# A change to a kernel

A Trainium2 kernel in Tile for eight cores. Each change is traced through the code before it is run; then its result is given, and at the end why.

## The inputs

From the reference program:

~~~python
kernel_name = 'mk_seq_preln_d1_jaxref_r4_335a24'
~~~

The reference program's inputs, by name, type and shape, before any split over the cores:

~~~text
L0_attn_x: bfloat16 [8, 1024, 256]
L0_attn_ln_g: bfloat16 [256]
L0_attn_ln_b: bfloat16 [256]
L0_attn_W_in: bfloat16 [1024, 256]
L0_attn_conv_w: bfloat16 [512, 4]
L0_attn_conv_b: bfloat16 [512]
L0_attn_W_xp: bfloat16 [48, 512]
L0_attn_W_dt: bfloat16 [512, 16]
L0_attn_b_dt: bfloat16 [512]
L0_attn_A_log: bfloat16 [512, 16]
L0_attn_D: bfloat16 [512]
L0_attn_W_out: bfloat16 [256, 512]
L0_ffn_router_w: bfloat16 [256, 8]
L0_ffn_router_b: bfloat16 [8]
L0_ffn_we_gate: bfloat16 [8, 256, 256]
L0_ffn_we_up: bfloat16 [8, 256, 256]
L0_ffn_we_down: bfloat16 [8, 256, 256]
~~~

## The kernel

This version passes the check below.

~~~python
from contextlib import ExitStack
from concourse import bass, masks, mybir
BF = mybir.dt.bfloat16
F32 = mybir.dt.float32
FH = mybir.dt.float16
U32 = mybir.dt.uint32
I32 = mybir.dt.int32
ALU = mybir.AluOpType
AF = mybir.ActivationFunctionType
ET = mybir.EngineType
EPS = 1e-5
CHUNKS = [(0, 256), (256, 512), (768, 256)]
NDA = 8
WARM = 7
LIMIT = {"S": 2.0, "G": 3.5, "T": 3.0}
RELEASE = "release"
class Meter:
    def __init__(self):
        self.t = {"V": 0.0, "S": 0.0, "G": 0.0, "T": 0.0}
        self.act = None
    def backlog(self, e):
        return self.t[e] - self.t["V"]
    def settle(self):
        for e in "SGT":
            self.t[e] = max(self.t[e], self.t["V"] - 0.3)
    def cost(self, e, op, args, kw):
        out = args[0] if args else kw["out"]
        shape = list(out.shape)
        n = 1
        for d in shape[1:]:
            n *= d
        if e == "S":
            c = 0.19 + n / 1200.0
            f = kw.get("func", args[2] if len(args) > 2 and op == "activation" else None)
            kind = {AF.Silu: "silu", AF.Softplus: "softplus", AF.Exp: "exp"}.get(f)
            if kind and kind != self.act:
                self.act = kind
                c += 1.28
            return c
        if e == "G":
            return 0.06 + n * 0.00198
        if e == "T":
            return 0.02 + n * 0.00055 * (4 if args[1].dtype == F32 else 1)
        if op == "tensor_tensor_scan":
            return 0.07 + n * 0.00209
        slow = any(getattr(a, "dtype", None) == F32 and len(getattr(a, "shape", ())) > 1 and a.shape[-1] > 1 for a in args)
        return 0.07 + n * (0.00104 if slow else 0.00052)
class Metered:
    def __init__(self, eng, key, meter):
        self.eng, self.key, self.meter = eng, key, meter
    def __getattr__(self, op):
        f = getattr(self.eng, op)
        if op in ("dma_start",) or not callable(f):
            return f
        def call(*args, **kw):
            self.meter.t[self.key] += self.meter.cost(self.key, op, args, kw)
            return f(*args, **kw)
        return call
def input_shard_spec():
    return {"L0_attn_x": (("core_a", "core_b", "hbm"), None, None)}
def kernel(tc, ins, outs):
    nc = tc.nc
    mt = Meter()
    V, S, G, T_ = (Metered(e, k, mt) for e, k in ((nc.vector, "V"), (nc.scalar, "S"), (nc.gpsimd, "G"), (nc.tensor, "T")))
    SY = nc.sync
    x_d = ins["L0_attn_x"]
    out = outs[0]
    NCH = len(CHUNKS)
    with ExitStack() as es:
        cst = es.enter_context(tc.sbuf_pool(name="cst", bufs=1))
        ch = es.enter_context(tc.sbuf_pool(name="ch", bufs=1))
        wk = es.enter_context(tc.sbuf_pool(name="wk", bufs=2))
        drp = es.enter_context(tc.tile_pool(name="drp", bufs=2, space=bass.MemoryType.DRAM))
        pb = es.enter_context(tc.psum_pool(name="pb", bufs=2))
        py = es.enter_context(tc.psum_pool(name="py", bufs=1))
        pf = es.enter_context(tc.psum_pool(name="pf", bufs=2))
        pk = es.enter_context(tc.psum_pool(name="pk", bufs=2))
        pa = es.enter_context(tc.psum_pool(name="pa", bufs=1))
        es.enter_context(tc.manual_schedule(engines={ET.Activation, ET.PE, ET.DVE, ET.Pool}))
        def ct(ci, shape, dt_, name, m=2):
            return ch.tile(shape, dt_, name=name, tag=f"{name}_{ci % m}", bufs=1)
        xt = cst.tile([128, 8, 256], BF, name="xt")
        xv = x_d[0, :, :].rearrange("(b p) d -> p b d", p=128)
        nb0 = CHUNKS[0][1] // 128
        SY.dma_start(out=xt[:, 0:nb0, :], in_=xv[:, 0:nb0, :])
        w_in = ch.tile([128, 8, 256], BF, name="w_in", tag="ev")
        wiv = ins["L0_attn_W_in"][:, :].rearrange("(a p) d -> p a d", p=128)
        cw = cst.tile([128, 4, 4], BF, name="cw")
        S.dma_start(out=cw[:], in_=ins["L0_attn_conv_w"][:, :].rearrange("(a p) k -> p a k", p=128))
        S.dma_start(out=w_in[:, 0:4, :], in_=wiv[:, 0:4, :])
        def colload(name, key, n):
            t = cst.tile([128, n], BF, name=name)
            SY.dma_start(out=t[:], in_=ins[key][:].rearrange("(a p) -> p a", p=128))
            return t
        lng_b = colload("lng_b", "L0_attn_ln_g", 2)
        lnb_b = colload("lnb_b", "L0_attn_ln_b", 2)
        cb_b = colload("cb_b", "L0_attn_conv_b", 4)
        S.dma_start(out=w_in[:, 4:8, :], in_=wiv[:, 4:8, :])
        wxp = cst.tile([48, 512], BF, name="wxp")
        SY.dma_start(out=wxp[:], in_=ins["L0_attn_W_xp"][:, :])
        wdt = cst.tile([128, 4, 16], BF, name="wdt")
        S.dma_start(out=wdt[:], in_=ins["L0_attn_W_dt"][:, :].rearrange("(a p) r -> p a r", p=128))
        alog = cst.tile([128, 4, 16], BF, name="alog")
        S.dma_start(out=alog[:], in_=ins["L0_attn_A_log"][:, :].rearrange("(a p) r -> p a r", p=128))
        bdt_b = colload("bdt_b", "L0_attn_b_dt", 4)
        Dp_b = colload("Dp_b", "L0_attn_D", 4)
        SY.dma_start(out=xt[:, nb0:8, :], in_=xv[:, nb0:8, :])
        w_out = ch.tile([128, 2, 512], BF, name="w_out", tag="x2n")
        SY.dma_start(out=w_out[:], in_=ins["L0_attn_W_out"][:, :].rearrange("(a p) e -> p a e", p=128))
        rw = cst.tile([128, 2, 8], BF, name="rw")
        SY.dma_start(out=rw[:], in_=ins["L0_ffn_router_w"][:, :].rearrange("(a p) e -> p a e", p=128))
        rb = cst.tile([128, 8], BF, name="rb")
        SY.dma_start(out=rb[:], in_=ins["L0_ffn_router_b"][:].unsqueeze(0).broadcast_to([128, 8]))
        wg = cst.tile([128, 8, 2, 256], BF, name="wg")
        wu = cst.tile([128, 8, 2, 256], BF, name="wu")
        wd = cst.tile([128, 8, 2, 256], BF, name="wd")
        idb = cst.tile([128, 128], BF, name="idb")
        masks.make_identity(nc, idb[:])
        mhalf = cst.tile([128, 8], F32, name="mhalf")
        V.memset(mhalf[:], -0.5)
        ebase = cst.tile([128, 64], F32, name="ebase")
        V.memset(ebase[:], 2.718281828459045)
        scr = cst.tile([128, 1], F32, name="scr")
        S.activation(scr[:], mhalf[:, 0:1], AF.Silu)
        stt = cst.tile([128, 8, 6], F32, name="stt")
        mvt = cst.tile([128, 8, 2], F32, name="mvt")
        smt = cst.tile([128, 7, 8], F32, name="smt")
        idh = cst.tile([128, 128], FH, name="idh")
        idf = cst.tile([128, 128], F32, name="idf")
        mk = cst.tile([128, 128, 2], FH, name="mk")
        sel = cst.tile([8, 8, 128], FH, name="sel")
        iota8 = cst.tile([128, 8], F32, name="iota8")
        rbf = cst.tile([128, 8], F32, name="rbf")
        rwf = cst.tile([128, 2, 8], F32, name="rwf")
        woT = cst.tile([128, 4, 256], BF, name="woT")
        wu4 = cst.tile([128, 2, 4, 4, 128], FH, name="wu4")
        wxT = cst.tile([128, 4, 48], BF, name="wxT")
        wdT = cst.tile([16, 512], BF, name="wdT")
        wzT = cst.tile([128, 2, 512], BF, name="wzT")
        dgD = cst.tile([128, 4, 128], BF, name="dgD")
        nA = cst.tile([128, 4, 16], F32, name="nA")
        cols = cst.tile([128, 16], F32, name="cols")
        lng, lnb, cb, bdt, Dp = cols[:, 0:2], cols[:, 2:4], cols[:, 4:8], cols[:, 8:12], cols[:, 12:16]
        cwf = cst.tile([128, 4, 4], F32, name="cwf")
        hst = cst.tile([128, 2, 4, 16], F32, name="hst")
        carry = set()
        wc = cst.tile([128, 2, 4, 16], F32, name="wc")
        wcb = cst.tile([128, 2, 4, 16], BF, name="wcb")
        def rsq(o, i, n):
            t = ch.tile([128, n], F32, name="rsqt", bufs=2)
            V.tensor_scalar(t[:], i, EPS, None, ALU.add)
            G.tensor_tensor(o, t[:], mhalf[:, 0:n], ALU.pow)
        def stats(bs, be):
            n = be - bs
            for b in range(bs, be):
                V.bn_stats(stt[:, b, :], xt[:, b, :])
            for b in range(bs, be):
                V.bn_aggr(mvt[:, b, :], stt[:, b, :])
            m, v = mvt[:, bs:be, 0], mvt[:, bs:be, 1]
            r1, q, g, sc, r1p, nmr, nms = (smt[:, i, bs:be] for i in range(7))
            rsq(r1, v, n)
            yield
            V.tensor_tensor(q, v, r1, ALU.mult)
            V.tensor_tensor(q, q, r1, ALU.mult)
            rsq(g, q, n)
            yield
            V.tensor_tensor(sc, r1, g, ALU.mult)
            V.tensor_scalar(r1p, r1, 1.0, None, ALU.add)
            V.scalar_tensor_tensor(nmr, m, -1.0, r1, ALU.mult, ALU.mult)
            V.scalar_tensor_tensor(nms, m, -1.0, sc, ALU.mult, ALU.mult)
        state = {}
        def vg():
            return G if mt.backlog("G") < 1.0 else V
        def evac():
            return S.copy if mt.backlog("S") < 0.4 else V.tensor_copy
        rr = [0]
        def pft(shape, dt_):
            return pf.tile(shape, dt_, name="pft")
        def pkt(shape, dt_):
            return pk.tile(shape, dt_, name="pkt")
        def any_t(shape, dt_):
            rr[0] += 1
            return (pft if rr[0] % 2 else pkt)(shape, dt_)
        def dgw_make(a, eng):
            t = wk.tile([128, 4, 128], BF, name="dgw", tag="hc", bufs=5)
            for k in range(4):
                if eng is S:
                    S.activation(t[:, k, :], idb[:], AF.Copy, scale=cwf[:, a, k : k + 1])
                else:
                    eng.tensor_scalar(t[:, k, :], idb[:], cwf[:, a, k : k + 1], None, ALU.mult)
            return t
        def wfold(a, dgw):
            for kd in range(2):
                p = any_t([128, 512], F32)
                T_.matmul(p[:], w_in[:, a, kd * 128 : (kd + 1) * 128], dgw[:], start=True, stop=True)
                dst = wu4[:, kd, a, :, :]
                if kd == 0:
                    S.copy(dst, p[:].rearrange("p (k e) -> p k e", k=4))
                else:
                    V.tensor_copy(dst, p[:].rearrange("p (k e) -> p k e", k=4))
        def prep_x():
            V.tensor_copy(cb, cb_b[:])
            p = any_t([128, 4, 48], BF)
            for a in range(4):
                T_.transpose(p[:, a, :], wxp[:, a * 128 : (a + 1) * 128], idb[0:48, 0:48])
            V.tensor_copy(wxT[:], p[:])
            p = any_t([16, 512], BF)
            for a in range(4):
                T_.transpose(p[:, a * 128 : (a + 1) * 128], wdt[:, a, :], idb[:])
            V.tensor_copy(wdT[:], p[:])
            V.tensor_copy(bdt, bdt_b[:])
        def prep_z():
            for kd in range(2):
                p = any_t([128, 512], BF)
                for a in range(4):
                    T_.transpose(p[:, a * 128 : (a + 1) * 128], w_in[:, 4 + a, kd * 128 : (kd + 1) * 128], idb[:])
                V.tensor_copy(wzT[:, kd, :], p[:])
        def prep_g():
            G.tensor_copy(mk[:], idb[:].unsqueeze(2).broadcast_to([128, 128, 2]))
            G.tensor_copy(nA[:], alog[:])
            G.tensor_tensor(nA[:].rearrange("p a n -> p (a n)"), ebase[:], nA[:].rearrange("p a n -> p (a n)"), ALU.pow)
            G.tensor_scalar(nA[:], nA[:], -1.0, None, ALU.mult)
            G.tensor_copy(Dp, Dp_b[:])
            for a in range(4):
                G.tensor_scalar(dgD[:, a, :], idb[:], Dp[:, a : a + 1], None, ALU.mult)
        def prep_late():
            for t, k in ((wg, "L0_ffn_we_gate"), (wu, "L0_ffn_we_up"), (wd, "L0_ffn_we_down")):
                SY.dma_start(out=t[:], in_=ins[k][:, :, :].rearrange("e (a p) f -> p e a f", p=128))
            yield
            for hh in range(2):
                p = pft([128, 4, 128], BF)
                for a in range(4):
                    T_.transpose(p[:, a, :], w_out[:, hh, a * 128 : (a + 1) * 128], idb[:])
                yield
                S.copy(woT[:, :, hh * 128 : (hh + 1) * 128], p[:])
                yield
            masks.make_identity(nc, idf[:])
            i8 = cst.tile([128, 8], I32, name="iota8i")
            G.iota(i8[:], pattern=[[1, 8]], base=0, channel_multiplier=0)
            yield
            V.tensor_copy(iota8[:], i8[:])
            V.tensor_copy(rbf[:], rb[:])
            V.tensor_copy(rwf[:], rw[:])
            V.tensor_copy(sel[:], idb[0:8, 0:8].unsqueeze(2).broadcast_to([8, 8, 128]))
            yield
        def front(ci, pro=False):
            t0, T = CHUNKS[ci]
            nb = T // 128
            b0 = t0 // 128
            ptile = any_t if pro else pft
            xh = ch.tile([128, nb, 256], FH, name="xh")
            res = ct(ci, [128, nb, 256], FH, "res", 3)
            xn = ct(ci, [128, 2, T + 3], FH, "xn")
            state[ci, "xn"], state[ci, "res"] = xn, res
            if ci == 0:
                V.memset(xn[:, :, 0:3], 0.0)
            else:
                po = state[ci - 1, "xn"]
                pT = CHUNKS[ci - 1][1]
                V.tensor_copy(xn[:, :, 0:3], po[:, :, pT : pT + 3])
            def affine(o, i, mul, add, V_args):
                if not pro and mt.backlog("S") < 0.5:
                    S.activation(o, i, AF.Identity, scale=mul, bias=add)
                else:
                    V.tensor_scalar(o, i, *V_args)
            for b in range(nb):
                k = b0 + b
                m_, s_, nm = mvt[:, k, 0:1], smt[:, 3, k : k + 1], smt[:, 6, k : k + 1]
                affine(xh[:, b, :], xt[:, k, :], s_, nm, (m_, s_, ALU.subtract, ALU.mult))
            yield
            ps = []
            for kd in range(2):
                p = ptile([128, T], FH)
                ps.append(p)
                for b in range(nb):
                    T_.transpose(p[:, b * 128 : (b + 1) * 128], xh[:, b, kd * 128 : (kd + 1) * 128], idh[:])
                if not pro:
                    yield
            for kd in range(2):
                S.activation(xn[:, kd, 3:], ps[kd][:], AF.Identity, scale=lng[:, kd : kd + 1], bias=lnb[:, kd : kd + 1])
            yield
            for b in range(nb):
                k = b0 + b
                r_, nm = smt[:, 4, k : k + 1], smt[:, 5, k : k + 1]
                affine(res[:, b, :], xt[:, k, :], r_, nm, (r_, nm, ALU.mult, ALU.add))
            uc = ct(ci, [128, 4, T], FH, "uc")
            sz = ct(ci, [128, 4, T], BF, "sz", 3)
            state[ci, "uc"], state[ci, "sz"] = uc, sz
            pend = {}
            def umm(a):
                p = pend[a] = ptile([128, T], F32)
                for i, (kd, k) in enumerate([(kd, k) for kd in range(2) for k in range(4)]):
                    T_.matmul(p[:], wu4[:, kd, a, k, :], xn[:, kd, k : k + T], start=i == 0, stop=i == 7)
            def zmm(a):
                p = pend[4 + a] = ptile([128, T], F32)
                for kd in range(2):
                    T_.matmul(p[:], wzT[:, kd, a * 128 : (a + 1) * 128], xn[:, kd, 3 : 3 + T], start=kd == 0, stop=kd == 1)
            Bt = ct(ci, [128, nb, 16], FH, "Bt")
            dh = ch.tile([16, T], BF, name="dh")
            dl = ch.tile([16, T], BF, name="dl")
            dt = ct(ci, [128, 4, T], F32, "dt")
            dtu = {}
            Bd = ct(ci, [128, nb, 8, 128, 2], FH, "Bd")
            dT = ct(ci, [128, 4, T], BF, "dT")
            Cb = ct(ci, [128, 16, T], FH, "Cb")
            state[ci, "Bd"], state[ci, "dT"], state[ci, "Cb"] = Bd, dT, Cb
            ev = V.tensor_copy if pro else (lambda o, i: evac()(o, i))
            def usilu(a):
                S.activation(uc[:, a, :], pend[a][:], AF.Silu, bias=cb[:, a : a + 1])
            def zsilu(a):
                S.activation(sz[:, a, :], pend[4 + a][:], AF.Silu)
            def xpB():
                p = pend["B"] = ptile([128, nb, 16], F32)
                for b in range(nb):
                    for a in range(4):
                        T_.matmul(p[:, b, :], uc[:, a, b * 128 : (b + 1) * 128], wxT[:, a, 16:32], start=a == 0, stop=a == 3)
            def xpd():
                p = pend["d"] = ptile([16, T], F32)
                for a in range(4):
                    T_.matmul(p[:], wxT[:, a, 0:16], uc[:, a, :], start=a == 0, stop=a == 3)
            def xpC():
                p = pend["C"] = ptile([16, T], F32)
                for a in range(4):
                    T_.matmul(p[:], wxT[:, a, 32:48], uc[:, a, :], start=a == 0, stop=a == 3)
            def dhl():
                ev(dh[:], pend["d"][:])
                V.tensor_tensor(dl[:], pend["d"][:], dh[:], ALU.subtract)
            def Cout():
                C = ch.tile([16, T], FH, name="C", tag="xh")
                ev(C[:], pend["C"][:])
                Cd = drp.tile([16, T], FH, name="Cd")
                SY.dma_start(out=Cd[:], in_=C[:])
                for g4 in range(4):
                    SY.dma_start(
                        out=Cb[:, 4 * g4 : 4 * g4 + 4, :],
                        in_=Cd[4 * g4 : 4 * g4 + 4, :].unsqueeze(0).broadcast_to([128, 4, T]),
                    )
            def dmm(a):
                p = pend["t", a] = ptile([128, T], F32)
                T_.matmul(p[:], wdT[:, a * 128 : (a + 1) * 128], dh[:], start=True, stop=False)
                T_.matmul(p[:], wdT[:, a * 128 : (a + 1) * 128], dl[:], start=False, stop=True)
            def splus(a):
                S.activation(dt[:, a, :], pend["t", a][:], AF.Softplus, bias=bdt[:, a : a + 1])
            def Bdiag(b, h, eng):
                eng.tensor_tensor(
                    Bd[:, b, 4 * h : 4 * h + 4],
                    mk[:].unsqueeze(1).broadcast_to([128, 4, 128, 2]),
                    Bt[:, b, 8 * h : 8 * h + 8].rearrange("p (g j) -> p g j", j=2).unsqueeze(2).broadcast_to([128, 4, 128, 2]),
                    ALU.mult,
                )
            def dtumul(a, eng):
                dtu[a] = ch.tile([128, T], BF, name="dtu", bufs=2)
                eng.tensor_tensor(dtu[a][:], dt[:, a, :], uc[:, a, :], ALU.mult)
                eng.memset(dt[:, a, 0:1], 1e30)
                state[ci, "dt"] = dt
                state[ci, "dta"] = a
            def wmul():
                G.tensor_tensor(wc[:, ci % 2], nA[:], dt[:, :, 0:1].broadcast_to([128, 4, 16]), ALU.mult)
            def wexp():
                S.activation(wc[:, ci % 2], wc[:, ci % 2], AF.Exp)
                state[ci, "w"] = 3
            def dtT(a):
                p = pend["T", a] = ptile([128, T], BF)
                for b in range(nb):
                    T_.transpose(p[:, b * 128 : (b + 1) * 128], dtu[a][:, b * 128 : (b + 1) * 128], idb[:])
            def dTev(a):
                S.copy(dT[:, a, :], pend["T", a][:])
                state[ci, "ready"] = a
            if pro:
                umm(0)
                umm(1)
                usilu(0)
                umm(2)
                usilu(1)
                umm(3)
                yield
                usilu(2)
                usilu(3)
                xpd()
                dhl()
                xpB()
                S.copy(Bt[:], pend["B"][:])
                zmm(0)
                zmm(1)
                zsilu(0)
                zsilu(1)
                zmm(2)
                zmm(3)
                zsilu(2)
                zsilu(3)
                for b in range(nb):
                    Bdiag(b, 0, V)
                dmm(0)
                dmm(1)
                splus(0)
                dmm(2)
                splus(1)
                dmm(3)
                splus(2)
                dtumul(0, V)
                splus(3)
                dtT(0)
                dtumul(1, V)
                xpC()
                dTev(0)
                yield
                Cout()
                for a in range(1, 4):
                    dtT(a)
                    if a == 1:
                        for b in range(nb):
                            Bdiag(b, 1, V)
                    if a < 3:
                        dtumul(a + 1, V)
                    yield
                    dTev(a)
                return
            umm(0)
            yield
            umm(1)
            yield
            yield "silu"
            for a in range(4):
                usilu(a)
                if a < 2:
                    umm(a + 2)
                else:
                    zmm(a - 2)
                yield
            zsilu(0)
            xpd()
            yield
            zsilu(1)
            zmm(2)
            yield
            dhl()
            zmm(3)
            yield
            zsilu(2)
            zsilu(3)
            yield RELEASE
            xpB()
            yield
            ev(Bt[:], pend["B"][:])
            xpC()
            yield
            Cout()
            yield
            for b in range(nb):
                for h in range(2):
                    Bdiag(b, h, vg())
                    yield
            dmm(0)
            dmm(1)
            yield
            yield "softplus"
            for a in range(4):
                splus(a)
                if a < 2:
                    dmm(a + 2)
                yield
            yield RELEASE
            wmul()
            dtumul(0, vg())
            yield
            dtumul(1, vg())
            yield
            yield "exp"
            wexp()
            yield RELEASE
            for a in range(4):
                dtT(a)
                yield
                dTev(a)
                if a < 2:
                    dtumul(a + 2, vg())
                yield
        def back(ci, o, U, tail=None, alt=False, pt=None):
            t0, T = CHUNKS[ci]
            res, yg = state[ci, "res"], state[ci, "sz"]
            nb = U // 128
            NE = 256 // U
            tg = {"xTf": "x2n"}
            if alt:
                tg = {"x2n": "dT_1", "xTf": "dT_1", "wb": "Bd_1", "sg": "Cb_1", "x2": "uc_1", "xTb": "xn_1"}
            def bt(shape, dt_, name, bufs=1):
                if name in tg:
                    return ch.tile(shape, dt_, name=name, tag=tg[name], bufs=1)
                if alt and name != "ob":
                    return ch.tile(shape, dt_, name=f"{name}_alt")
                return ch.tile(shape, dt_, name=name, bufs=bufs)
            x2 = bt([128, nb, 256], F32, "x2")
            st = bt([128, nb, 6], F32, "st2")
            mv = bt([128, nb, 2], F32, "mv2")
            r2 = bt([128, nb], F32, "r2")
            x2n = bt([128, nb, 256], F32, "x2n")
            ptile = pt or pkt
            p = ptile([128, nb, 256], F32)
            for b in range(nb):
                for a in range(4):
                    T_.matmul(p[:, b, :], yg[:, a, o + b * 128 : o + (b + 1) * 128], woT[:, a, :], start=a == 0, stop=False)
                T_.matmul(p[:, b, :], idh[:], res[:, o // 128 + b, :], start=False, stop=True)
            yield
            if tail is None:
                yield
                yield
                evac()(x2[:], p[:])
            else:
                V.tensor_copy(x2[:], p[:])
            for b in range(nb):
                V.bn_stats(st[:, b, :], x2[:, b, :])
            for b in range(nb):
                V.bn_aggr(mv[:, b, :], st[:, b, :])
            rsq(r2[:], mv[:, :, 1], nb)
            yield
            yield
            yield
            nm2 = bt([128, nb], F32, "nm2")
            on_act = tail is None and mt.backlog("S") < 0.5
            if on_act:
                V.scalar_tensor_tensor(nm2[:], mv[:, :, 0], -1.0, r2[:], ALU.mult, ALU.mult)
            for b in range(nb):
                if on_act:
                    S.activation(x2n[:, b, :], x2[:, b, :], AF.Identity, scale=r2[:, b : b + 1], bias=nm2[:, b : b + 1])
                else:
                    V.tensor_scalar(x2n[:, b, :], x2[:, b, :], mv[:, b, 0:1], r2[:, b : b + 1], ALU.subtract, ALU.mult)
            yield
            xTf = bt([128, 2, U], F32, "xTf")
            xTb = bt([128, 2, U], BF, "xTb")
            p = ptile([128, 2, U], F32)
            for kd in range(2):
                for b in range(nb):
                    T_.transpose(p[:, kd, b * 128 : (b + 1) * 128], x2n[:, b, kd * 128 : (kd + 1) * 128], idf[:])
            yield
            (evac() if tail is None else V.tensor_copy)(xTb[:], p[:])
            S.copy(xTf[:], p[:])
            yield
            sg = bt([128, 8, 2, U], BF, "sg")
            def gu(w, e0):
                p = ptile([128, NE, 2, U], F32)
                for e in range(NE):
                    for f in range(2):
                        for kd in range(2):
                            T_.matmul(p[:, e, f, :], w[:, e0 + e, kd, f * 128 : (f + 1) * 128], xTb[:, kd, :], start=kd == 0, stop=kd == 1)
                return p
            L = bt([128, nb, 8], F32, "L")
            m8 = bt([128, nb, 8], F32, "m8")
            i8 = bt([128, nb, 8], U32, "i8")
            i8f = bt([128, nb, 2], F32, "i8f")
            w12 = bt([128, nb, 3], F32, "w12")
            w8 = bt([128, 2, nb, 8], F32, "w8")
            wT = bt([8, U], FH, "wT")
            wb = bt([128, 8, U], FH, "wb")
            def router():
                p = ptile([128, nb, 8], F32)
                for b in range(nb):
                    for kd in range(2):
                        T_.matmul(p[:, b, :], xTf[:, kd, b * 128 : (b + 1) * 128], rwf[:, kd, :], start=kd == 0, stop=kd == 1)
                yield
                V.tensor_tensor(L[:], p[:], rbf[:].unsqueeze(1).broadcast_to([128, nb, 8]), ALU.add)
                for b in range(nb):
                    V.max(m8[:, b, :], L[:, b, :])
                V.tensor_tensor(w12[:, :, 2:3], m8[:, :, 1:2], m8[:, :, 0:1], ALU.subtract)
                G.tensor_tensor(w12[:, :, 2], ebase[:, 0:nb], w12[:, :, 2], ALU.pow)
                for b in range(nb):
                    V.max_index(i8[:, b, :], m8[:, b, :], L[:, b, :])
                V.tensor_copy(i8f[:], i8[:, :, 0:2])
                yield
                yield
                yield
                V.tensor_scalar(w12[:, :, 0:1], w12[:, :, 2:3], 1.0, None, ALU.add)
                V.reciprocal(w12[:, :, 0:1], w12[:, :, 0:1])
                V.tensor_tensor(w12[:, :, 1:2], w12[:, :, 2:3], w12[:, :, 0:1], ALU.mult)
                for b in range(nb):
                    for i in range(2):
                        WE.tensor_scalar(w8[:, i, b, :], iota8[:], i8f[:, b, i : i + 1], w12[:, b, i : i + 1], ALU.is_equal, ALU.mult)
                WE.tensor_tensor(w8[:, 0], w8[:, 0], w8[:, 1], ALU.add)
                yield
                p = ptile([8, U], F32)
                for b in range(nb):
                    T_.transpose(p[:, b * 128 : (b + 1) * 128], w8[:, 0, b, :], idf[:])
                yield
                (evac() if tail is None else V.tensor_copy)(wT[:], p[:])
                if tail is None:
                    wd_ = drp.tile([8, U], FH, name="wd_")
                    SY.dma_start(out=wd_[:], in_=wT[:])
                    SY.dma_start(out=wb[:], in_=wd_[:].unsqueeze(0).broadcast_to([128, 8, U]))
                    return
                yield
                for e0 in range(0, 8, 512 // U):
                    p = ptile([128, 512 // U, U], F32)
                    for j in range(512 // U):
                        T_.matmul(p[:, j, :], sel[:, e0 + j, :], wT[:], start=True, stop=True)
                    yield
                    V.tensor_copy(wb[:, e0 : e0 + 512 // U, :], p[:])
            nE = 8 // NE
            WE = G if tail is None else V
            rt = router()
            pg = [gu(wg, 0)]
            next(rt)
            yield
            next(rt)
            pg.append(gu(wg, NE))
            yield
            yield "silu"
            for i in range(nE):
                S.activation(sg[:, i * NE : (i + 1) * NE], pg[i][:], AF.Silu)
                if i + 2 < nE:
                    pg.append(gu(wg, (i + 2) * NE))
                if next(rt, "end") == "end":
                    rt = iter(())
                yield
            yield RELEASE
            for _ in rt:
                yield
            while state.get("acc") and tail is None:
                yield
            state["acc"] = True
            acc = pa.tile([128, nb, 256], F32, name="acc") if tail != 1 else pb.tile([128, nb, 256], F32, name="bp")
            def sgw(i):
                e0 = i * NE
                (vg() if tail is None else V).tensor_tensor(
                    sg[:, e0 : e0 + NE], sg[:, e0 : e0 + NE], wb[:, e0 : e0 + NE, :].unsqueeze(2).broadcast_to([128, NE, 2, U]), ALU.mult
                )
            def down(e0, aw):
                for e in range(NE):
                    for b in range(nb):
                        for f in range(2):
                            T_.matmul(
                                acc[:, b, :],
                                aw[:, e, f, b * 128 : (b + 1) * 128],
                                wd[:, e0 + e, f, :],
                                start=e0 + e == 0 and b == 0 and f == 0,
                                stop=e0 + e == 7 and f == 1,
                                skip_group_check=True,
                            )
            if tail is None:
                for _ in range(4):
                    yield
                sgw(0)
                yield
                sgw(1)
                yield
                sgw(2)
            else:
                sgw(0)
                sgw(1)
                sgw(2)
            pu = [gu(wu, 0)]
            yield
            paw = None
            for i in range(nE):
                e0 = i * NE
                if i + 1 < nE:
                    pu.append(gu(wu, e0 + NE))
                aw = wk.tile([128, NE, 2, U], BF, name="aw", bufs=2)
                if tail is None and mt.backlog("S") < 0.5:
                    us = wk.tile([128, NE, 2, U], BF, name="us", bufs=1)
                    S.copy(us[:], pu[i][:])
                    V.tensor_tensor(aw[:], us[:], sg[:, e0 : e0 + NE], ALU.mult)
                else:
                    V.tensor_tensor(aw[:], pu[i][:], sg[:, e0 : e0 + NE], ALU.mult)
                if i + 3 < nE:
                    sgw(i + 3)
                if paw:
                    down(*paw)
                paw = (e0, aw)
                yield
            down(*paw)
            yield
            yield
            ob = bt([128, nb * 256], BF, "ob", 2)
            V.tensor_tensor(ob[:], acc[:].rearrange("p b d -> p (b d)"), x2[:].rearrange("p b d -> p (b d)"), ALU.add)
            state["acc"] = False
            if tail is None:
                send([(t0 + o, U, ob)])
            else:
                state["ob", tail] = (t0 + o, U, ob)
            yield
        def send(parts):
            evs = []
            for i, (t, U, ob) in enumerate(parts):
                evs.append(ch.tile([128, 8, U * 2], BF, name="ev", tag="Bd_0" if i else "ev"))
            with tc.collective(replica_groups=[list(range(8))], shared_outs=[e[:] for e in evs], sems=len(parts)) as cc:
                for e, sem, (t, U, ob) in zip(evs, cc.sems, parts):
                    cc.remote_dma_broadcast_einops(e[:], ob[:], remote_sem=sem, repeat="R p f -> S p R f")
                for e, sem in zip(evs, cc.sems):
                    cc.wait_inc(sem, 16, acquire=[e[:]])
            for e, (t, U, ob) in zip(evs, parts):
                for b in range(U // 128):
                    SY.dma_start(
                        out=out[:, t + b * 128 : t + (b + 1) * 128, :].rearrange("r p d -> p r d"),
                        in_=e[:, :, b * 256 : (b + 1) * 256],
                    )
        seq = [(ci, a, n) for ci in range(NCH) for a in range(4) for n in range(16)]
        NS = len(seq)
        dA_t, bp_t, hh_t, hc_t, y_t = {}, {}, {}, {}, {}
        done = {}
        emitted, bpe, ymp, yep = [0], [0], [0], [0]
        def exp_to(s):
            while emitted[0] <= min(s, NS - 1):
                e = emitted[0]
                ci, a, n = seq[e]
                if state.get((ci, "dta"), -1) < a:
                    return
                T = CHUNKS[ci][1]
                k = 512 // T
                if n % k == 0:
                    dA_t["cur"] = wk.tile([128, k, T], F32, name="dA", bufs=NDA)
                t = dA_t["cur"]
                S.activation(t[:, n % k, :], state[ci, "dt"][:, a, :], AF.Exp, scale=nA[:, a, n : n + 1])
                dA_t[e] = t
                done[e] = mt.t["S"]
                emitted[0] += 1
        def bp_to(s):
            while bpe[0] <= min(s, NS - 1):
                ci, a, n = seq[bpe[0]]
                if state.get((ci, "ready"), -1) < a:
                    return
                T = CHUNKS[ci][1]
                w = None
                if ci:
                    c2 = ci % 2
                    w = wcb[:, c2, a, :]
                    if (ci, a) not in carry:
                        G.tensor_tensor(w, wc[:, c2, a, :], hst[:, 1 - c2, a, :], ALU.mult)
                        carry.add((ci, a))
                k = 512 // T
                p = pb.tile([128, k, T], F32, name="bp")
                for b in range(T // 128):
                    T_.matmul(
                        p[:, :, b * 128 : (b + 1) * 128],
                        state[ci, "dT"][:, a, b * 128 : (b + 1) * 128],
                        state[ci, "Bd"][:, b, n // 2, :, n % 2 : n % 2 + k].rearrange("p t j -> p j t"),
                        start=True,
                        stop=w is None or b > 0,
                        skip_group_check=True,
                    )
                    if b == 0 and w is not None:
                        T_.matmul(p[:, :, 0], idb[:], w[:, n : n + k], start=False, stop=True, skip_group_check=True)
                bp_t[bpe[0]] = p
                done["b", bpe[0]] = mt.t["T"]
                bpe[0] += k
        def ymm(s):
            n = seq[s][2]
            if n == 3:
                while yep[0] < s - 3:
                    yev(yep[0])
                    yep[0] += 1
                for i in range(3):
                    ymm1(s - 3 + i)
            if n >= 3:
                ymm1(s)
        def ymm1(s):
            ci, a, n = seq[s]
            T = CHUNKS[ci][1]
            k, g = 512 // T, 1024 // T
            if n == 0:
                if a % k == 0:
                    y_t["cur"] = py.tile([128, k, T], F32, name="y")
                y_t[ci, a] = y_t["cur"][:, a % k, :]
                T_.matmul(y_t[ci, a], dgD[:, a, :], state[ci, "uc"][:, a, :], start=True, stop=False)
            T_.matmul(y_t[ci, a], idb[:], hc_t[ci, a, n // g][:, n % g, :], start=False, stop=n == 15)
        def yev(s):
            ci, a, n = seq[s]
            if n == 15:
                sz = state[ci, "sz"]
                V.tensor_tensor(sz[:, a, :], y_t[ci, a], sz[:, a, :], ALU.mult)
        def lag(ci):
            return 8 if CHUNKS[ci][1] == 256 else 6
        def scan_step(s):
            ci, a, n = seq[min(s, NS - 1)]
            T = CHUNKS[ci][1]
            k, g = 512 // T, 1024 // T
            if s < NS:
                exp_to(s + k - 1)
                bp_to(s - s % k + k)
            YD = lag(ci)
            while yep[0] <= min(s - YD - 3, NS - 1):
                yev(yep[0])
                yep[0] += 1
            while ymp[0] <= min(s - YD, NS - 1):
                ymm(ymp[0])
                ymp[0] += 1
            if s >= NS:
                return
            if n % g == 0:
                hh_t[0] = wk.tile([128, g, T], BF, name="hh", bufs=3)
            hh = hh_t[0]
            if n % k == 0:
                mt.t["V"] = max(mt.t["V"], done[s + k - 1] + 0.1, done["b", s] + 0.1)
                V.tensor_tensor_scan(
                    hh[:, n % g : n % g + k, :].rearrange("p k t -> p (k t)"),
                    dA_t[s][:].rearrange("p k t -> p (k t)"),
                    bp_t.pop(s)[:].rearrange("p k t -> p (k t)"),
                    0.0,
                    ALU.mult,
                    ALU.add,
                )
            dA_t.pop(s)
            if n % g == g - 1:
                q = n // g
                if ci + 1 < NCH:
                    G.tensor_copy(hst[:, ci % 2, a, g * q : g * q + g], hh[:, :, T - 1])
                hc = wk.tile([128, g, T], BF, name="hc", bufs=5)
                (V if s == NS - 1 or mt.backlog("G") > 2.2 else G).tensor_tensor(hc[:], hh[:], state[ci, "Cb"][:, g * q : g * q + g, :], ALU.mult)
                hc_t[ci, a, q] = hc
        class Stream:
            def __init__(self):
                self.q = []
                self.credit = 0.0
                self.kind = None
                self.want = None
                self.ok = lambda: True
            def busy(self):
                return bool(self.q)
            def step(self, other):
                if not self.q:
                    return False
                if self.want:
                    if other.kind not in (None, self.want) or not (other.kind or self.want == "exp" or self.ok()):
                        return False
                    self.kind, self.want = self.want, None
                    return self.step(other)
                while True:
                    r = next(self.q[0], "end")
                    if r == RELEASE:
                        self.kind = None
                    else:
                        break
                if r == "end":
                    self.q.pop(0)
                elif r is not None:
                    self.want = r
                    return self.step(other)
                return True
        F, B = Stream(), Stream()
        def units(ci):
            T = CHUNKS[ci][1]
            return [(ci, o, 256) for o in range(0, T, 256)]
        def prologue():
            nb0 = CHUNKS[0][1] // 128
            warm = pa.tile([128, 4, 128], F32, name="acc")
            for _ in range(9):
                T_.matmul(warm[:], idb[:], idb[:].unsqueeze(1).broadcast_to([128, 4, 128]), start=True, stop=True)
            st = stats(0, nb0)
            next(st)
            V.tensor_copy(idh[:], idb[:])
            V.tensor_copy(cwf[:], cw[:])
            next(st)
            d0 = dgw_make(0, V)
            d3 = dgw_make(3, S)
            d1 = dgw_make(1, V)
            wfold(0, d0)
            next(st, None)
            G.tensor_copy(lng, lng_b[:])
            G.tensor_copy(lnb, lnb_b[:])
            f = front(0, pro=True)
            next(f)
            d2 = dgw_make(2, V)
            wfold(1, d1)
            wfold(3, d3)
            next(f)
            wfold(2, d2)
            prep_g()
            prep_x()
            next(f)
            prep_z()
            next(f)
            F.q.append(f)
            F.q.append(stats(nb0, 8))
            F.q.append(prep_late())
        prologue()
        def room():
            return all(mt.backlog(e) < LIMIT[e] for e in LIMIT)
        s, ED = 0, 11
        late = None
        now = [0]
        def ok():
            k = 512 // CHUNKS[seq[now[0]][0]][1]
            return now[0] < 0 or emitted[0] >= min(NS, now[0] + k * 5) or seq[emitted[0]][0] != seq[now[0]][0]
        F.ok = B.ok = ok
        for e in "SGT":
            mt.t[e] = mt.t["V"]
        while s < NS + ED + 1:
            ci = seq[min(s, NS - 1)][0]
            if s < NS and s == ci * 64 and ci + 1 < NCH:
                F.q.append(front(ci + 1))
            if s < NS and ci >= 1 and s == ci * 64 + ED + 1:
                us = units(ci - 1)
                if ci == NCH - 1 and len(us) > 1:
                    F.q.append(back(*us[0], pt=pft))
                    late = back(*us[1], alt=True)
                else:
                    B.q.extend(back(*u) for u in us)
            if s < NS and late and s == ci * 64 + ED + 7:
                B.q.append(late)
                late = None
            if s < NS:
                nci, na, _ = seq[min(s + 4, NS - 1)]
                now[0] = -1 if state.get((nci, "ready"), -1) < na else s
                while state.get((nci, "ready"), -1) < na:
                    if not F.step(B):
                        B.step(F)
                if not (F.kind or B.kind):
                    k = 512 // CHUNKS[ci][1]
                    top = s + k * (NDA - 1) - 1
                    exp_to(min(s + 2 * k - 1, top))
                    while s % k == 0 and emitted[0] <= min(top, NS - 1) and mt.backlog("S") < 1.1:
                        e0 = emitted[0]
                        exp_to(e0)
                        if emitted[0] == e0:
                            break
            now[0] = s if s < NS else -1
            if s + 6 < NS:
                cj, aj, nj = seq[s + 6]
                if cj and nj == 0 and state.get((cj, "w"), -1) >= aj:
                    c2 = cj % 2
                    G.tensor_tensor(wcb[:, c2, aj, :], wc[:, c2, aj, :], hst[:, 1 - c2, aj, :], ALU.mult)
                    carry.add((cj, aj))
            scan_step(s)
            mt.settle()
            if F.busy() and (s < 6 or F.kind or room()):
                F.step(B)
            if B.busy() and (B.kind or room()):
                B.step(F)
            if s < NS and CHUNKS[ci][1] == 512:
                for x, y in ((F, B), (B, F)):
                    if x.kind:
                        x.step(y)
            s += 1
        now[0] = -1
        S.activation(scr[:], mhalf[:, 0:1], AF.Silu)
        while F.busy() or B.busy():
            F.step(B)
            B.step(F)
        F.q.append(back(NCH - 1, 0, 128, 0, pt=pft))
        B.q.append(back(NCH - 1, 128, 128, 1, alt=True))
        hot = pb.tile([128, 512], F32, name="bp")
        def warm(k):
            for _ in range(k):
                T_.matmul(hot[:], idb[:], wzT[:, 0, :], start=True, stop=True)
        it = 0
        while F.busy() or B.busy():
            for x, y in ((F, B), (B, F)):
                if x.busy():
                    x.step(y)
                if it < WARM:
                    warm(1)
            it += 1
        send([state["ob", 0], state["ob", 1]])
~~~

## The check

Each version is built for the chip and then run in the instruction-level simulator with its race detector on. The run must end, and the outputs must be finite and agree with the reference within bounds. A version can fail by a data race, a semaphore race, a deadlock, NaN or inf, wrong values, a read of memory that it has not written, or a refusal by the build. The simulator fills memory that was never written with NaN and refuses most reads of bytes that still belong to an earlier tile. Tile gives a tile its slot at its first write; tiles of one tag take their slots in the order in which the code first writes them, while other ready work may be reordered; a deadlock over slots is found when the kernel is built.

## Change 1, to the kernel above

~~~diff
--- before.py
+++ after.py
@@ -610,6 +610,10 @@
                 if next(rt, "end") == "end":
                     rt = iter(())
                 yield
+                if tail is None and i == nE // 2 - 1:
+                    yield RELEASE
+                    yield
+                    yield "silu"
             yield RELEASE
             for _ in rt:
                 yield
~~~

### Trace

1. The diff has one hunk, in the Silu loop of `back`. When `tail is None` and `i == nE // 2 - 1`, the generator gives up the activation kind, spends one plain step, then asks for `"silu"` again. No tile, shape, tag, index or operand is altered. The order in which the two streams append to the engine queues is altered. With U=256, NE=1 and nE=8, the gap falls between i=3 and i=4. The tail calls have U=128 and skip it.

2. Stream protocol. On RELEASE, `step` sets `self.kind = None` and continues to the plain yield, which returns. The next step receives `"silu"` and proceeds only if the other stream's kind is None or silu, and `ok()` holds when the other has none. Outside a kind, a step also needs `room()`. Can the Python loop spin for ever? In the `ready` loop `now[0]` is -1, so `ok()` is true, and a holder of another kind can always be stepped to its release. No spin.

3. What is live at the gap? `pk` has bufs=2 and one tag, `pkt`. Router yields: two `next(rt)` come before the loop, then i=0 reaches the third, i=1 the fourth, i=2 the fifth, i=3 the sixth. That last piece runs `p = ptile([8, U], F32)` and its transposes. At i=3 the order is Silu of pg3, `gu` for pg5, then these transposes. pg4 and pg5 hold both slots, so the transposes wait for the Silu of pg4, which is i=4 and now lies beyond the gap.

4. The engines listed in `manual_schedule` keep code order, and the transposes stand in the PE queue. Every matmul written in the gap therefore waits behind them. Does any ScalarE instruction written in the gap wait on such a matmul? If so, the Silu of pg4 behind it on ScalarE never runs, and slot and queue form a cycle. Previously B's next turn brought i=4, with at most one step of the other stream between.

5. Exp in the gap, chunk 1, k=1. With i=3 at s0, `bp` for s0+1 is already written. Exp runs to s+6 and reuses the `dA` slot of scan s-2. Its first dependence on a blocked bp (s0+2) comes at s=s0+4. A gap of one or two trips does not reach it; a long one does.

6. The F stream beside `back(0)`. B is queued at s=76. Its twelfth step asks for silu, about s=87. Chunk 1 steps a kind holder twice per trip: i=0,1 at 87, i=2,3 at 88. The gap is B's step at 89, and i=4 at 90 at the earliest. F is stepped first in both 89 and 90, so two F steps fall inside.

7. Where is `front(2)` then? If it starts at s=64: six early steps, silu about s=70 to 73, xpB through `dmm` to about 80, softplus about 81, exp about 85. That places `dtT(0)` at 85, `dTev(0)` at 86, and so on: `dtT(2)` at 89 and `dTev(2)` at 90. `dTev` is `S.copy(dT[:, a, :], pend["T", a][:])`, ahead of the Silu of pg4 on ScalarE, and it reads transposes queued behind the blocked ones. That closes a cycle.

8. Other alignments. If F starts about four trips later, it is waiting for `"exp"` when B releases. It then gives `wexp` (fed by GpSimd `wmul`, already written) and `dtT(0)`, and B regains silu in the same trip: no cycle. If F is later still, it waits for softplus. `splus(0)` and `splus(1)` are fed by earlier matmuls, but `splus(2)` reads `dmm(2)`, written in the gap, while B is refused silu. That is a cycle again. The exact alignment depends on the meter and `room()`, not fully computable here.

9. Chunk 2: `back(1,0)` on `pf` starts at 140, the late one at 146. At F's gap (155) the other stream is at steps 9 and 10; step 9's copy reads transposes written at 153, before the block. At B's gap (161, 162) F only yields. No cycle if `ok()` holds at once.

10. Values, bytes and semaphores: no formula is edited and the tile order in `pk` is unchanged, and Tile makes the waits. Races, NaN and space close there.

11. Forecast: the gap is placed just after a PE instruction that needs the postponed Silu. Two of three plausible alignments with `front(2)` put a ScalarE read of a blocked PE result in front of it. A deadlock over slots at build is likelier than a pass, though timing may spare it.

Verdict before the run: it deadlocks (chance of passing: 38 in 100).

### Result

The version deadlocked.

~~~text
concourse.bass_interp.DeadlockException: Deadlock detected!
Tile pkt_1638 (needed by I-1639, InstMatmult from kernel.py::57) is waiting for a slot of tag 'pkt' (without tag= or offset=, a tile's tag is its name) of pool 'pk' (bufs=2); all of that tag's slots are held by pkt_1619, pkt_1633.
If the tiles on a line above must be live at the same time, raise bufs= for their tag or give some of them another tag.
Core 0, ins I-1640, InstMatmult from kernel.py::57 deadlocked waiting for instruction I-1639, InstMatmult from kernel.py::57 to start in instruction I-1640
Core 0, ins I-1643, InstMatmult from kernel.py::57 deadlocked waiting for instruction I-1640, InstMatmult from kernel.py::57 to start in instruction I-1643
Core 0, ins I-1647, InstMatmult from kernel.py::57 deadlocked waiting for instruction I-1644, InstMatmult from concourse/kernels/
~~~

## Trying a fix

Step 4 found it: `pkt_1638` is the router's transpose tile (I-1639, I-1640), and `pkt_1633`, four matmuls wide, is pg5; `pkt_1619` is pg4, its Silu postponed. The gap must follow i=4, which emits that Silu and the copy to `wT`.

~~~diff
--- before.py
+++ after.py
@@ -611,5 +611,5 @@
                     rt = iter(())
                 yield
-                if tail is None and i == nE // 2 - 1:
+                if tail is None and i == nE // 2:
                     yield RELEASE
                     yield
~~~

After i=4, pg5 and pg6 are the two live tiles. The slot that pg6 needs is freed by the `wT` copy, already emitted, so no TensorE instruction awaits a postponed Silu. This holds on `pf` too. The remaining risk is a long gap that pushes `back(0)` past s=140, where `back(1,0)` shares its single-buffered tags; roughly twenty trips of slack make that unlikely. Chance of passing: 87 in 100.

The patched version passed the check.

The pass bears out the cause: with the release one turn later the build orders the program. The patched version was not run on a chip. The patch cures the fault for the check, keeps all of the change except the gap's place, and adds no wait. The "roughly twenty trips of slack" is an estimate. The words "must follow i=4" are too strict: by the code a gap after i=2 would also leave no TensorE instruction waiting for a postponed Silu, since the router's transposes are not written yet; that place was not run. Making `pk` deeper would be no free alternative: the printed pools already use eight PSUM banks.

## Why change 1 failed

The rule comes from the code and the message. PE keeps the written order, so an instruction on it that waits for a slot holds everything written behind it. A release between it and the code that frees the slot is unsafe where the other stream or the scan can put on ScalarE, in between, an instruction that waits, directly or through others, for a later PE result; where nothing of that kind comes in between, no cycle forms.

Before the change, Silu(pg4) came at B's next turn, with no release between. Which ScalarE instruction closed the cycle rests on the alignment; `dTev` or `splus` of `front(2)` is likely.

On a chip. The build stops while the instructions are being ordered, so no program exists and nothing reaches a chip.

The trace in hindsight. The forecast was right, by the real cause. Steps 3 and 4 decided it: the transposes at i=3 want pg4's slot, and its Silu "now lies beyond the gap". Recounted and holding: the sixth `next(rt)` at i=3, and 140 and 146 as the trips at which the chunk 2 backs are queued. Two remarks are too broad, because the loop on `ready` is not like a main turn: it steps the streams without asking `room()` (step 2), and it steps F again and again until F is refused or ready, so "at most one step of the other stream between" (step 4) does not hold there. Steps 6 to 8 rest on an assumed pace of `room()`. The first result settles that some alignment closes the cycle, not which. The patched version passes with the gap one turn later, which agrees with the cause but does not settle the alignment, nor step 9's `ok()` condition for the gap at i=3.

To carry over. When a generator that interleaves with another stream gains a yield or release, list which tiles hold the slots of each tag in use at that point. Check whether an in-order engine already has an instruction waiting for a slot that only code after the gap frees.
